# A change to a kernel

A Trainium2 kernel in raw Bass. Each change is traced through the code before it is run; then its result is given, and at the end why.

## The inputs

From the reference program:

~~~python
kernel_name = 'mk_audio_tower_d2_tok_audfeat768_r4_a696b9'
~~~

The reference program's inputs, by name, type and shape:

~~~text
x: float32 [64, 90, 750]
L0_tok_W: float32 [192, 1440]
L0_tok_b: float32 [192]
L0_attn_qkv_weight: float32 [576, 192]
L0_attn_qkv_bias: float32 [576]
L0_attn_proj_weight: float32 [192, 192]
L0_attn_proj_bias: float32 [192]
L0_ffn_gate_w: float32 [192, 4]
L0_ffn_gate_b: float32 [4]
L0_ffn_gate_center: float32 [4]
L0_ffn_w1: float32 [4, 192, 768]
L0_ffn_b1: float32 [4, 768]
L0_ffn_w2: float32 [4, 768, 192]
L0_ffn_b2: float32 [4, 192]
L1_attn_wq: float32 [192, 192]
L1_attn_bq: float32 [192]
L1_attn_wk: float32 [192, 192]
L1_attn_bk: float32 [192]
L1_attn_wv: float32 [192, 192]
L1_attn_bv: float32 [192]
L1_attn_w1: float32 [96, 12]
L1_attn_b1: float32 [96]
L1_attn_w2: float32 [12, 8]
L1_attn_b2: float32 [12]
L1_attn_w3: float32 [48, 1]
L1_attn_b3: float32 [48]
L1_attn_w4: float32 [12, 4]
L1_attn_b4: float32 [12]
L1_ffn_Wg: float32 [192, 8]
L1_ffn_bg: float32 [8]
L1_ffn_W1: float32 [8, 192, 768]
L1_ffn_b1: float32 [8, 768]
L1_ffn_W2: float32 [8, 768, 192]
L1_ffn_b2: float32 [8, 192]
~~~

## The kernel

This version passes the check below. Parts that the changes do not touch are left out, as marked.

~~~python
from contextlib import ExitStack
import concourse.bass as bass
from concourse import mybir
F32 = mybir.dt.float32
BF16 = mybir.dt.bfloat16
I32 = mybir.dt.int32
U32 = mybir.dt.uint32
ALU = mybir.AluOpType
ACT = mybir.ActivationFunctionType
AX = mybir.AxisListType
B, CH, T_IN = 64, 90, 750
PATCH, N = 16, 46
C = 192
CA, CB = C // 2, C // 2
TOK = B * N
GB = 8
G = B // GB
GT = GB * N
H, HD = 12, 16
PAIRS = H // 2
PB = PAIRS // 2
NN = 2 * N
# ... lines 23 to 33 left out
class Tower:
# ... lines 35 to 48 left out
    def constants(self):
        nc = self.nc
        with ExitStack() as ctx:
            made = self.semaphore(ctx, "const_made")
            block = ctx.enter_context(nc.Block())
            ident, head, pairsel = self.ident, self.head_mask, self.pair_rows
            @block.gpsimd
            def _(pool):
# ... lines 57 to 71 left out
                after(pool.affine_select(out=pairsel[:, :], in_=pairsel[:, :], compare_op=ALU.is_ge, fill=0.0,
                                         base=0, pattern=[[1, NN]], channel_multiplier=-N))
                after(pool.affine_select(out=pairsel[:, :], in_=pairsel[:, :], compare_op=ALU.is_ge, fill=0.0,
                                         base=N - 1, pattern=[[-1, NN]], channel_multiplier=N))
# ... lines 76 to 91 left out
    def embed(self):
        nc, inp, hT = self.nc, self.inp, self.hT
        x_d = inp["x"][:, :, 0:N * PATCH]
        with ExitStack() as ctx:
# ... lines 96 to 100 left out
            xs = [sb(f"x_group{i}", [96, GB, N * PATCH]) for i in range(2)]
# ... lines 102 to 113 left out
            def _(sp):
# ... lines 115 to 118 left out
                for s in range(2):
                    sp.dma_start(xs[s][0:CH, :, :], x_d[s * GB:(s + 1) * GB].rearrange("b c t -> c b t"))\
                      .then_inc(x_in[s], 16)
                with sp.Fori(0, G // 2 - 1) as i:
                    for s in range(2):
                        sp.wait_ge(y_done[s], i + 1)
                        sp.dma_start(xs[s][0:CH, :, :],
                                     x_d[bass.ds((i * 2 + 2 + s) * GB, GB)].rearrange("b c t -> c b t"))\
# ... lines 127 to 133 left out
            def _(pe):
# ... lines 135 to 144 left out
                with pe.Fori(0, G // 2) as i:
                    for s in range(2):
# ... lines 147 to 149 left out
                        for k in range(2):
                            cols, rows = seg(k)
                            for p in range(PATCH):
                                mm = pe.matmul(psY[s][k][0:rows, 0:GT], wT[:, p, cols],
                                               xs[s][:, :, p:N * PATCH:PATCH], start=(p == 0), stop=(p == PATCH - 1))
# ... lines 155 to 181 left out
    def layernorm(self, name):
        nc, hT, xT = self.nc, self.hT, self.xT
        with ExitStack() as ctx:
# ... lines 185 to 219 left out
            def _(dve):
# ... lines 221 to 224 left out
                with dve.Fori(0, G // 2) as i:
# ... lines 226 to 232 left out
                    for s in range(2):
# ... lines 234 to 236 left out
                        for k in range(2):
                            dve.tensor_tensor(xT[k][0:CA, bass.ds((i * 2 + s) * GT, GT)], cen[s][k][0:CA, :],
                                              inv[s][0:CA, :], ALU.mult).then_inc(normed[s], 1)
            @block.gpsimd
            def _(pool):
                for s in range(2):
                    pool.sem_inc(squared[s], 2)
                with pool.Fori(0, G // 2) as i:
                    for s in range(2):
                        pool.wait_ge(centred[s], i * 2 + 4)
                        pool.wait_ge(var[s], i + 1)
                        for k in range(2):
                            pool.tensor_tensor(sq[s][k][0:CA, :], cen[s][k][0:CA, :], cen[s][k][0:CA, :],
                                               ALU.mult).then_inc(squared[s], 1)
# ... lines 251 to 264 left out
    def attention0(self):
# ... lines 266 to 268 left out
        HALF = GB // 2
        with ExitStack() as ctx:
# ... lines 271 to 281 left out
            qT, kT = sb("qT", [96, 2, GT]), sb("kT", [96, 2, GT])
            qm = sb("q_masked", [96, 2, 3, GB, NN])
            v = sb("v", [96, GB, C])
            shifted = [sb(f"shifted{e}", [NN, 2, PAIRS, N]) for e in range(2)]
            top = [sb(f"top{e}", [NN, 2, PAIRS]) for e in range(2)]
            total = [sb(f"total{e}", [NN, 2, PAIRS]) for e in range(2)]
            inv_total = [sb(f"inv_total{e}", [NN, 2, PAIRS]) for e in range(2)]
# ... lines 289 to 297 left out
            kept = [sem(f"ring_kept{s}") for s in range(2)]
            xg_made, q_masked = sem("xg_made"), sem("q_masked")
            soft = [sem(f"soft_step{e}") for e in range(2)]
            raised = [sem(f"raised{e}") for e in range(2)]
            p_made = [sem(f"p_made{e}") for e in range(2)]
            p_turned = [sem(f"p_turned{k}") for k in range(2)]
            pT_made = [sem(f"pT_made{k}") for k in range(2)]
            pT_used = [sem(f"pT_used{k}") for k in range(2)]
            o_half, o_kept = sem("o_half"), sem("o_kept")
            block = ctx.enter_context(nc.Block())
            TURNED = 3
            QJOB, KJOB, VJOB, SJOB, PJOB = 0, 1, 2, 4, 8
            per = JOBS // 2
            slot_free = lambda i, job: i * per + job // 2 + 1
            job_full = lambda i, job: i * per + job // 2 + 1
            job_kept = lambda i, job: i * per + job // 2 + 2
            @block.sync
            def _(sp):
                sp.dma_start(w_nat[:, 0:6, :], inp["L0_attn_qkv_weight"].rearrange("(r e) c -> e r c", e=96)).then_inc(w_in, 16)
                sp.dma_start(w_nat[:, 6:8, :], inp["L0_attn_proj_weight"].rearrange("(r e) c -> e r c", e=96)).then_inc(w_in, 16)
                sp.dma_start(wT[1][96:97, 0:3, :], inp["L0_attn_qkv_bias"].rearrange("(a r c) -> a r c", a=1, r=3)).then_inc(rows_in, 16)
                sp.dma_start(wT[1][96:97, 3, :], inp["L0_attn_proj_bias"].rearrange("(a c) -> a c", a=1)).then_inc(rows_in, 16)
            @block.gpsimd
            def _(pool):
                pool.memset(v[:, :, :], 0.0).then_inc(zeroed, 1)
                for k in range(2):
                    pool.memset(pT[k][:, :, :], 0.0).then_inc(zeroed, 1)
                pool.wait_ge(zeroed, 3)
                pool.memset(oT[96:97, 1, :], 1.0).then_inc(zeroed, 1)
                pool.memset(xg[96:97, 1, :], 1.0).then_inc(zeroed, 1)
                pool.wait_ge(zeroed, 5)
                for s in range(2):
                    pool.sem_inc(kept[s], 1)
                pool.wait_ge(x_scaled, 2)
                with pool.Fori(0, G) as i:
                    for s in range(2):
# ... lines 334 to 347 stand in the diff
                for r in range(ROUNDS):
                    if r >= 2:
                        pe.wait_ge(wT_made, 2 * r - 2)
                    srcs = [w_nat[:, 2 * r + a, CA * k:CA * k + CA] for k in range(2) for a in range(2)]
                    self.turn_blocks(pe, psT[r % 2], srcs, 96).then_inc(w_turned, 1)
                pe.wait_ge(w_scaled, 2)
                pe.wait_ge(x_scaled, 2)
                pe.wait_ge(wT_made, 2 * ROUNDS)
                pe.wait_ge(rows_in, 32)
                pe.wait_ge(zeroed, 5)
                for k in range(2):
                    pe.sem_inc(p_turned[k], TURNED)
                    pe.sem_inc(pT_used[k], 1)
                with pe.Fori(0, G) as i:
                    def project(job, what, blocks):
                        pe.wait_ge(kept[job % 2], slot_free(i, job))
                        for j, m in enumerate(blocks):
                            for k in range(2):
                                r = CA + k
                                rhs = oT[0:r, k, :] if what == 3 else xT[k][0:r, bass.ds(i * GT, GT)]
                                mm = pe.matmul(ring[job % 2][0:CA, j, 0:GT], wT[k][0:r, what, CA * m:CA * m + CA], rhs,
                                               start=(k == 0), stop=(k == 1))
                        mm.then_inc(full[job % 2], 1)
                    project(QJOB, 0, [0, 1])
                    project(KJOB, 1, [0, 1])
                    pe.wait_ge(xg_made, i * 2 + 2)
                    for d in range(2):
                        job = VJOB + d
                        pe.wait_ge(kept[job % 2], slot_free(i, job))
                        for n in range(4):
                            b = 4 * d + n
                            for k in range(2):
                                r = CA + k
                                mm = pe.matmul(ring[job % 2][0:N, n // 2, C * (n % 2):C * (n % 2) + C],
                                               xg[0:r, k, N * b:N * b + N], wT[k][0:r, 2, :],
                                               start=(k == 0), stop=(k == 1))
                        mm.then_inc(full[job % 2], 1)
                    def scores(bb):
                        job = SJOB + bb
                        pe.wait_ge(kept[job % 2], slot_free(i, job))
                        for j in range(2):
                            b = 2 * bb + j
                            for pr in range(PAIRS):
                                mm = pe.matmul(ring[job % 2][0:NN, j, N * pr:N * pr + N], qm[:, pr // 3, pr % 3, b, :],
                                               kT[:, pr // 3, N * b:N * b + N], start=True, stop=True)
                        mm.then_inc(full[job % 2], 1)
                    pe.wait_ge(kept[KJOB % 2], job_kept(i, KJOB))
                    pe.wait_ge(q_masked, i * H + H)
                    for m in range(2):
                        pe.wait_ge(pT_made[m], i * GB + 1)
                    scores(0)
                    scores(1)
                    for b in range(GB):
# ... lines 401 to 404 left out
                        for k in range(2):
                            for r in range(3):
                                mm = pe.transpose(psT[k][0:N, NN * r:NN * r + NN],
# ... lines 408 to 413 left out
                        for k in range(2):
                            pe.wait_ge(pT_made[k], i * GB + b + 2)
# ... lines 416 to 424 left out
            def _(act):
# ... lines 426 to 434 left out
                with act.Fori(0, G) as i:
                    act.wait_ge(full[QJOB % 2], job_full(i, QJOB))
                    act.activation(qT[:, :, :], ring[QJOB % 2][0:CA, :, 0:GT], ACT.Copy, scale=HD ** -0.5)\
                       .then_inc(kept[QJOB % 2], 1)
                    for d in range(2):
                        job = VJOB + d
                        act.wait_ge(full[job % 2], job_full(i, job))
                        act.activation(v[0:N, 4 * d:4 * d + 4, :].rearrange("n (j a) c -> n j (a c)", j=2),
                                       ring[job % 2][0:N, :, 0:2 * C], ACT.Copy).then_inc(kept[job % 2], 1)
                    def raise_(bb):
                        act.wait_ge(kept[(SJOB + bb) % 2], job_kept(i, SJOB + bb))
# ... lines 446 to 449 left out
                    for b in range(GB):
                        for k in range(2):
                            act.wait_ge(p_turned[k], i * GB + b + 1 + TURNED)
                            act.wait_ge(pT_used[k], i * GB + b + 1)
                            act.activation(pT[k][0:N, :, :].rearrange("n r m -> n (r m)"), psT[k][0:N, 0:3 * NN], ACT.Copy)\
# ... lines 455 to 458 left out
            def _(dve):
                for k in range(2):
                    dve.tensor_reduce(gmax[:, k:k + 1], xT[k][0:CA, :], AX.X, ALU.max, apply_absolute_value=True)\
                       .then_inc(maxed, 1)
                for r in range(ROUNDS):
                    dve.wait_ge(w_turned, r + 1)
                    for k in range(2):
                        dve.tensor_copy(wT[k][0:CA, r, :], psT[r % 2][0:CA, C * k:C * k + C]).then_inc(wT_made, 1)
                dve.wait_ge(wT_made, 6)
                for k in range(2):
                    dve.tensor_reduce(wmax[:, k:k + 1], wT[k][0:CA, 0:3, :], AX.XY, ALU.max, apply_absolute_value=True)\
                       .then_inc(maxed, 1)
                dve.wait_ge(logs, 2)
                dve.tensor_scalar(expo[:, :], lnw[:, :], -0.65, None, ALU.mult).then_inc(scale_step, 1)
                dve.wait_ge(scale_step, 1)
                dve.scalar_tensor_tensor(out=expo[:, :], in0=lng[:, :], scalar=0.35, in1=expo[:, :], op0=ALU.mult,
                                         op1=ALU.add).then_inc(scale_step, 1)
                dve.wait_ge(raised2, 1)
                dve.tensor_scalar(pow2[:, :].bitcast(I32), raw[:, :].bitcast(I32), 0x7F800000, None, ALU.bitwise_and)\
                   .then_inc(scale_step, 1)
                dve.wait_ge(scale_step, 3)
                dve.tensor_tensor(above[:, :], raw[:, :], pow2[:, :], ALU.subtract).then_inc(scale_step, 1)
                dve.scalar_tensor_tensor(out=below[:, :], in0=pow2[:, :], scalar=2.0, in1=raw[:, :], op0=ALU.mult,
                                         op1=ALU.subtract).then_inc(scale_step, 1)
                dve.wait_ge(scale_step, 5)
                dve.tensor_tensor(up[:, :], above[:, :], below[:, :], ALU.is_gt).then_inc(scale_step, 1)
                dve.wait_ge(scale_step, 6)
                dve.scalar_tensor_tensor(out=scale[:, :], in0=up[:, :], scalar=1.0, in1=pow2[:, :], op0=ALU.add,
                                         op1=ALU.mult).then_inc(scale_step, 1)
                dve.wait_ge(scale_step, 7)
                dve.reciprocal(inv_scale[:, :], scale[:, :]).then_inc(scale_step, 1)
                for k in range(2):
                    dve.tensor_scalar(wT[k][0:CA, 0:3, :], wT[k][0:CA, 0:3, :], scale[:, k:k + 1], None, ALU.mult)\
                       .then_inc(w_scaled, 1)
                dve.wait_ge(scale_step, 8)
                for k in range(2):
                    dve.tensor_scalar(xT[k][0:CA, :], xT[k][0:CA, :], inv_scale[:, k:k + 1], None, ALU.mult)\
# ... lines 496 to 501 stand in the diff
                        e, job, n = bb % 2, SJOB + bb, (i * 2 + bb // 2) * 3
                        src = ring[job % 2][0:NN, :, 0:PAIRS * N].rearrange("m j (p n) -> m j p n", p=PAIRS)
                        dve.wait_ge(full[job % 2], job_full(i, job))
                        dve.wait_ge(p_turned[1], i * GB + 2 * bb + 1)
                        dve.tensor_reduce(top[e][:, :, :], src, AX.X, ALU.max).then_inc(soft[e], 1)
                        dve.wait_ge(soft[e], n + 1)
                        dve.tensor_tensor(shifted[e][:, :, :, :], src,
                                          top[e][:, :, :].rearrange("m j (p a) -> m j p a", a=1).to_broadcast([NN, 2, PAIRS, N]),
                                          ALU.subtract).then_inc(kept[job % 2], 1)
                    def normalise(bb):
                        e, n = bb % 2, (i * 2 + bb // 2) * 3
                        dve.wait_ge(raised[e], i * 2 + bb // 2 + 1)
                        dve.tensor_reduce(total[e][:, :, :], shifted[e][:, :, :, :], AX.X, ALU.add).then_inc(soft[e], 1)
                        dve.wait_ge(soft[e], n + 2)
                        dve.reciprocal(inv_total[e][:, :, :], total[e][:, :, :]).then_inc(soft[e], 1)
                        dve.wait_ge(soft[e], n + 3)
                        dve.tensor_tensor(shifted[e][:, :, :, :], shifted[e][:, :, :, :],
                                          inv_total[e][:, :, :].rearrange("m j (p a) -> m j p a", a=1).to_broadcast([NN, 2, PAIRS, N]),
                                          ALU.mult).then_inc(p_made[e], 1)
                    def keep_outputs(d):
                        for k in range(2):
                            src = psO[k][0:CA, 0:4 * NN].rearrange("c (b s n) -> c b s n", b=4, s=2)
                            dst = oT[0:CA, k, 4 * N * d:4 * N * d + 4 * N].rearrange("c (b n) -> c b n", b=4)
                            dve.wait_ge(pT_used[k], i * GB + 4 * d + 4 + 1)
                            dve.tensor_scalar(dst, src[:, :, 0, :], self.half_mask[0:CA, 0:1], None, ALU.mult)\
                               .then_inc(o_half, 1)
                            dve.wait_ge(o_half, i * 4 + 2 * d + k + 1)
                            dve.scalar_tensor_tensor(out=dst, in0=src[:, :, 1, :], scalar=self.half_mask[0:CA, 1:2],
                                                     in1=dst, op0=ALU.mult, op1=ALU.add).then_inc(o_kept, 1)
                    shift(0)
                    shift(1)
                    normalise(0)
                    shift(2)
                    normalise(1)
                    shift(3)
                    normalise(2)
# ... lines 538 to 540 left out
                    for m in range(2):
# ... lines 542 to 544 left out
                        dve.tensor_tensor(h_at, h_at, ring[job % 2][0:CA, 0, 0:GT], ALU.add).then_inc(kept[job % 2], 1)
    def attention1(self):
        nc, inp, hT, xT = self.nc, self.inp, self.hT, self.xT
        JOBS = 36
        QJOB, KJOB, VJOB, AJOB = 0, 2, 10, 12
        NC = 22
        W2, B2, W3, B3, W4, B4 = 0, 8, 9, 13, 17, 21
        HB = H // 2
        KR = 96 + HB
        HALF = 4
        with ExitStack() as ctx:
# ... lines 556 to 559 left out
            kmixT = [sb(f"kmixT{k}", [97, O1, C]) for k in range(2)]
            wide = sb("conv_wide", [NN, PAIRS, NC])
            kmix = sb("kmix", [KR, 2, GB, O1, N])
            qm = sb("q_masked", [KR, 2, 3, GB, NN])
            qT, xg = sb("qT", [96, 2, GT]), sb("xg", [97, 2, GT])
            v, aT = sb("v", [96, GB, C]), sb("aT", [96, GB, NN])
            ring = [ps(f"ring{s}", [128, 2, 512]) for s in range(2)]
            psT = [ps(f"turn{h}", [128, 512]) for h in range(2)]
            psO = ps("o", [128, 2, 512])
            self.attention1_weights(wT, kmixT, wide, kmix, qm, qT, xg, v, aT, ring, psT)
            maps = [sb(f"maps{s}", [NN, GB, O1, N]) for s in range(2)]
            mid = [sb(f"mid{s}", [NN, GB, N]) for s in range(2)]
            fine = [sb(f"fine{s}", [NN, O3, GT]) for s in range(2)]
            amap = [sb(f"amap{s}", [NN, GB, N]) for s in range(2)]
            full = [sem(f"ring_full{s}") for s in range(2)]
            kept = [sem(f"ring_kept{s}") for s in range(2)]
            xg_made, q_masked = sem("xg_made"), sem("q_masked")
            mid_step, mid_made = sem("mid_step"), sem("mid_made")
            fine_made = sem("fine_made")
            amap_step, amap_made = sem("amap_step"), sem("amap_made")
            turned = [sem(f"turned{h}") for h in range(2)]
            aT_made = [sem(f"aT_made{h}") for h in range(2)]
            o_done = [sem(f"o_done{h}") for h in range(2)]
            o_half, o_kept = sem("o_half"), sem("o_kept")
            block = ctx.enter_context(nc.Block())
            per = JOBS // 2
            slot_free = lambda i, job: i * per + job // 2 + 1
            job_full = lambda i, job: i * per + job // 2 + 1
            job_kept = lambda i, job: i * per + job // 2 + 2
            const = lambda p, c: wide[:, p, c:c + 1]
            @block.gpsimd
            def _(pool):
                for s in range(2):
                    pool.sem_inc(kept[s], 1)
                with pool.Fori(0, G) as i:
                    for s in range(2):
# ... lines 596 to 609 stand in the diff
                    pe.sem_inc(turned[h], 2)
                    pe.sem_inc(o_done[h], 1)
                with pe.Fori(0, G) as i:
                    x_at = bass.ds(i * GT, GT)
                    for m in range(2):
                        job = QJOB + m
                        pe.wait_ge(kept[job % 2], slot_free(i, job))
                        for k in range(2):
                            r = CA + k
                            mm = pe.matmul(ring[job % 2][0:CA, 0, 0:GT], wT[k][0:r, 0, CA * m:CA * m + CA],
                                           xT[k][0:r, x_at], start=(k == 0), stop=(k == 1))
                        mm.then_inc(full[job % 2], 1)
                    for o in range(O1):
                        job = KJOB + o
                        pe.wait_ge(kept[job % 2], slot_free(i, job))
                        for m in range(2):
                            for k in range(2):
                                r = CA + k
                                mm = pe.matmul(ring[job % 2][0:CA, m, 0:GT], kmixT[k][0:r, o, CA * m:CA * m + CA],
                                               xT[k][0:r, x_at], start=(k == 0), stop=(k == 1))
                        mm.then_inc(full[job % 2], 1)
                    pe.wait_ge(xg_made, i * 2 + 2)
                    for d in range(2):
                        job = VJOB + d
                        pe.wait_ge(kept[job % 2], slot_free(i, job))
                        for n in range(4):
                            b = 4 * d + n
                            for k in range(2):
                                r = CA + k
                                mm = pe.matmul(ring[job % 2][0:N, n // 2, C * (n % 2):C * (n % 2) + C],
                                               xg[0:r, k, N * b:N * b + N], wT[k][0:r, 1, :],
                                               start=(k == 0), stop=(k == 1))
                        mm.then_inc(full[job % 2], 1)
                    def first_maps(p, bb):
                        job = AJOB + 4 * p + bb
                        pe.wait_ge(kept[job % 2], slot_free(i, job))
                        for j in range(2):
                            b = 2 * bb + j
                            mm = pe.matmul(ring[job % 2][0:NN, j, 0:O1 * N], qm[:, p // 3, p % 3, b, :],
                                           kmix[:, p // 3, b, :, :], start=True, stop=True)
                        mm.then_inc(full[job % 2], 1)
                    def turn(p, product_first):
                        for h in range(2):
                            for b in range(4 * h, 4 * h + 4):
                                at = psT[h][0:N, NN * (b % 4):NN * (b % 4) + NN]
# ... lines 655 to 659 left out
                    def turn_waits(p):
                        pe.wait_ge(amap_made, i * PAIRS + p + 1 + 2)
                        for h in range(2):
                            pe.wait_ge(aT_made[h], i * PAIRS + p + 1)
                    def outputs(p):
# ... lines 665 to 667 left out
                        for h in range(2):
                            pe.wait_ge(aT_made[h], i * PAIRS + p + 2)
# ... lines 670 to 673 left out
                    for k in range(2):
                        pe.wait_ge(kept[k], job_kept(i, VJOB + k))
                    pe.wait_ge(q_masked, i * H + H)
                    for p in range(PAIRS):
# ... lines 678 to 687 left out
                    for p in (PAIRS - 2, PAIRS - 1):
# ... lines 689 to 692 left out
            def _(act):
                act.sem_inc(fine_made, 2 * O3)
                with act.Fori(0, G) as i:
                    for m in range(2):
                        job = QJOB + m
                        act.wait_ge(full[job % 2], job_full(i, job))
                        act.activation(qT[:, m, :], ring[job % 2][0:CA, 0, 0:GT], ACT.Copy, scale=C ** -0.5)\
                           .then_inc(kept[job % 2], 1)
                    for o in range(0, O1, 2):
                        job = KJOB + o
                        act.wait_ge(full[job % 2], job_full(i, job))
                        act.activation(kmix[0:CA, :, :, o, :], ring[job % 2][0:CA, :, 0:GT].rearrange("c k (b n) -> c k b n", b=GB),
                                       ACT.Copy).then_inc(kept[job % 2], 1)
                    for d in range(2):
                        job = VJOB + d
                        act.wait_ge(full[job % 2], job_full(i, job))
                        act.activation(v[0:N, 4 * d:4 * d + 4, :].rearrange("n (j a) c -> n j (a c)", j=2),
                                       ring[job % 2][0:N, :, 0:2 * C], ACT.Copy).then_inc(kept[job % 2], 1)
                    def third(p):
                        act.wait_ge(mid_made, i * PAIRS + p + 1 + 2)
                        act.wait_ge(amap_made, i * PAIRS + p + 1)
                        for j in range(O3):
                            act.activation(fine[p % 2][:, j, :], mid[p % 2][:, :, :].rearrange("m b n -> m (b n)"), ACT.Relu,
                                           bias=const(p, B3 + j), scale=const(p, W3 + j)).then_inc(fine_made, 1)
                    for p in range(PAIRS):
                        act.wait_ge(mid_made, i * PAIRS + p + 1)
                        for bb in range(4):
                            job = AJOB + 4 * p + bb
                            act.wait_ge(full[job % 2], job_full(i, job))
                            act.activation(maps[p % 2][:, 2 * bb:2 * bb + 2, :, :].rearrange("m j o n -> m j (o n)"),
                                           ring[job % 2][0:NN, :, 0:O1 * N], ACT.Relu).then_inc(kept[job % 2], 1)
                            if bb == 1 and p >= 1:
                                third(p - 1)
                    third(PAIRS - 1)
            @block.vector
            def _(dve):
                dve.sem_inc(mid_made, 2)
                dve.sem_inc(amap_made, 2)
                dve.sem_inc(o_kept, 2)
# ... lines 732 to 737 stand in the diff
                        dve.tensor_copy(kmix[0:CA, :, :, o, :], ring[job % 2][0:CA, :, 0:GT].rearrange("c k (b n) -> c k b n", b=GB))\
                           .then_inc(kept[job % 2], 1)
                    def second(p):
                        m = maps[p % 2]
                        for s in range(2):
                            dve.wait_ge(kept[s], job_kept(i, AJOB + 4 * p + 2 + s))
                        dve.wait_ge(fine_made, (i * PAIRS + p) * O3 + O3)
                        for o in range(O1):
                            n = (i * PAIRS + p) * (O1 - 1) + o
                            if o == 0:
                                ins = dve.tensor_scalar(mid[p % 2][:, :, :], m[:, :, 0, :], const(p, W2), const(p, B2), ALU.mult, ALU.add)
                            else:
                                dve.wait_ge(mid_step, n)
                                ins = dve.scalar_tensor_tensor(out=mid[p % 2][:, :, :], in0=m[:, :, o, :], scalar=const(p, W2 + o),
                                                               in1=mid[p % 2][:, :, :], op0=ALU.mult, op1=ALU.add)
                            ins.then_inc(mid_step if o < O1 - 1 else mid_made, 1)
                    def fourth(p):
                        f = fine[p % 2]
                        out = amap[p % 2][:, :, :].rearrange("m b n -> m (b n)")
                        dve.wait_ge(fine_made, (i * PAIRS + p) * O3 + O3 + 2 * O3)
                        dve.wait_ge(turned[1], i * PAIRS + p + 1)
                        for j in range(O3):
                            n = (i * PAIRS + p) * (O3 - 1) + j
                            if j == 0:
                                ins = dve.tensor_scalar(out, f[:, 0, :], const(p, W4), const(p, B4), ALU.mult, ALU.add)
                            else:
                                dve.wait_ge(amap_step, n)
                                ins = dve.scalar_tensor_tensor(out=out, in0=f[:, j, :], scalar=const(p, W4 + j), in1=out,
                                                               op0=ALU.mult, op1=ALU.add)
                            ins.then_inc(amap_step if j < O3 - 1 else amap_made, 1)
                    def keep_turned(p):
                        for h in range(2):
                            dve.wait_ge(turned[h], i * PAIRS + p + 1 + 2)
                            dve.wait_ge(o_done[h], i * PAIRS + p + 1)
                            dve.tensor_copy(aT[0:N, 4 * h:4 * h + 4, :].rearrange("n b m -> n (b m)"), psT[h][0:N, 0:4 * NN])\
                               .then_inc(aT_made[h], 1)
                    def keep_outputs(k):
                        for h in range(2):
                            src = psO[0:CA, h, 0:4 * NN].rearrange("c (b s n) -> c b s n", b=4, s=2)
                            dst = hT[k][0:CA, bass.ds(i * GT + h * (GT // 2), GT // 2)].rearrange("c (b n) -> c b n", b=4)
                            dve.wait_ge(o_done[h], i * PAIRS + 3 * k + 3 + 1)
                            dve.scalar_tensor_tensor(out=dst, in0=src[:, :, 0, :], scalar=self.half_mask[0:CA, 0:1], in1=dst,
                                                     op0=ALU.mult, op1=ALU.add).then_inc(o_half, 1)
                            dve.wait_ge(o_half, i * 4 + 2 * k + h + 1)
                            dve.scalar_tensor_tensor(out=dst, in0=src[:, :, 1, :], scalar=self.half_mask[0:CA, 1:2], in1=dst,
                                                     op0=ALU.mult, op1=ALU.add).then_inc(o_kept, 1)
                    for p in range(PAIRS):
                        if p == PAIRS - 1:
# ... lines 786 to 791 left out
                    keep_turned(PAIRS - 2)
                    fourth(PAIRS - 1)
                    keep_turned(PAIRS - 1)
                    keep_outputs(1)
    def attention1_weights(self, wT, kmixT, wide, kmix, qm, qT, xg, v, aT, ring, psT):
        nc, inp = self.nc, self.inp
        HB, KR = H // 2, 96 + H // 2
        NC = wide.shape[2]
        with ExitStack() as ctx:
# ... lines 801 to 806 left out
            conv = sb("conv", [2, PAIRS, NC])
            small = sb("small", [HB, 3, 96])
# ... lines 809 to 839 left out
            def _(pe):
# ... lines 841 to 846 left out
                pe.transpose(bank[0:HB, 0, 0:96], self.head_mask[0:96, 0:HB], self.ident[0:96, 0:96])
                for k in range(2):
                    mm = pe.transpose(bank[0:HB, 0, 96 + 96 * k:192 + 96 * k], w1_nat[:, HB * k:HB * k + HB], self.ident[0:96, 0:96])
# ... lines 850 to 855 left out
                pe.matmul(ring[1][0:NN, 0, 0:PAIRS * NC], self.pair_rows[:, :], conv[:, :, :], start=True, stop=True)\
# ... lines 857 to 869 left out
            def _(dve):
# ... lines 871 to 876 left out
                dve.tensor_copy(small[:, :, :].rearrange("h a e -> h (a e)"), ring[0][0:HB, 0, 0:288]).then_inc(small_made, 1)
# ... lines 878 to 880 left out
                dve.tensor_copy(wide[:, :, :].rearrange("m p c -> m (p c)"), ring[1][0:NN, 0, 0:PAIRS * NC]).then_inc(wide_made, 1)
                dve.wait_ge(spread_made, 1)
                dve.wait_ge(diag_made, 1)
                for k in range(2):
                    for o in range(O1):
                        ins = dve.tensor_tensor(mixer[:, k, o, :, :], spread[:, k, :, o:o + 1].to_broadcast([96, H, HD]),
                                                diag[:, :].rearrange("p (a d) -> p a d", a=1).to_broadcast([96, H, HD]), ALU.mult)
                        ins.then_inc(mixer_made, 1)
                dve.wait_ge(b1_in, 16)
                for k in range(2):
                    for b in range(GB):
                        dve.tensor_copy(kmix[96:KR, k, b, :, :],
                                        b1_rows[96:KR, k, :].rearrange("h (o n) -> h o n", n=1).to_broadcast([HB, O1, N])).then_inc(rows_made, 1)
                    for h in range(HB):
                        dve.tensor_copy(qm[96:KR, k, h // 2, :, :].rearrange("c b (s n) -> c b s n", s=2)[:, :, h % 2, :],
                                        self.ident[96:KR, 96 + h:97 + h].rearrange("c (b n) -> c b n", b=1).to_broadcast([HB, GB, N]))\
# ... lines 897 to 923 left out
    def route(self, name, E, TOPK, tiles, gate_w, gate_b, centre, pos, weight, expert_of, h_rows, sorted_x, loads):
# ... lines 925 to 927 left out
        S = len(sources)
        with ExitStack() as ctx:
# ... lines 930 to 954 left out
            psP, psC = ps("before", [128, 512]), ps("counts", [128, 512])
# ... lines 956 to 966 left out
            def _(sp):
# ... lines 968 to 972 left out
                sp.dma_start(sorted_x.rearrange("(t p) c -> p t c", p=128),
                             self.zeros[:, :].rearrange("p (t c) -> p t c", t=1).to_broadcast([128, tiles, C])).then_inc(cleared, 16)
# ... lines 975 to 1054 left out
            def _(dve):
# ... lines 1056 to 1061 left out
                over_e = lambda m: m[:, :].rearrange("p (j a) -> p j a", a=1).to_broadcast([128, RT, E])
                over_j = lambda m: m[:, :].rearrange("p (a e) -> p a e", a=1).to_broadcast([128, RT, E])
# ... lines 1064 to 1085 left out
                for t in range(TOPK):
                    step(dve.tensor_reduce(best[t][:, :], score[:, :, :], AX.X, ALU.max))
                    step(dve.tensor_tensor(work[:, :, :], score[:, :, :], over_e(best[t]), ALU.is_equal))
                    step(dve.tensor_tensor(work[:, :, :], work[:, :, :], over_j(e_code), ALU.mult))
                    step(dve.tensor_reduce(code[:, :], work[:, :, :], AX.X, ALU.min))
                    step(dve.tensor_tensor(pick[t][:, :, :], over_e(code), over_j(e_code), ALU.is_equal))
                    step(dve.tensor_tensor(pick[t][:, :, :], pick[t][:, :, :],
                                           self.row_valid[:, :, :].rearrange("p g (q a) -> p (g q) a", a=1).to_broadcast([128, RT, E]),
                                           ALU.mult))
                    if t < TOPK - 1:
                        step(dve.scalar_tensor_tensor(out=score[:, :, :], in0=pick[t][:, :, :], scalar=-3.0e38,
                                                      in1=score[:, :, :], op0=ALU.mult, op1=ALU.add))
                if TOPK == 2:
# ... lines 1099 to 1103 left out
                    step(dve.tensor_tensor(weight[1][:, :], weight[1][:, :], weight[0][:, :], ALU.mult))
# ... lines 1105 to 1129 left out
                step(dve.tensor_scalar(starts[:, :], starts[:, :], 128.0, None, ALU.mult))
# ... lines 1131 to 1133 left out
                for t in range(TOPK):
                    step(dve.tensor_tensor(work[:, :, :], row_of[:, :, :], pick[t][:, :, :], ALU.mult))
# ... lines 1136 to 1139 left out
                step(dve.tensor_tensor(passed[:, :, :], t_index[:, :].rearrange("p (t a) -> p t a", a=1).to_broadcast(in_t),
                                       end[:, :].rearrange("p (a e) -> p a e", a=1).to_broadcast(in_t), ALU.is_ge))
                step(dve.tensor_reduce(count_of[:, :], passed[:, :, :], AX.X, ALU.add))
                step(dve.tensor_scalar(expert_of[:, :], count_of[:, :], float(E - 1), None, ALU.min))
    def run_experts(self, name, E, tiles, func, w1, w2, b2, expert_of, weights_in, sorted_x, sorted_y):
        nc = self.nc
        BODY = (tiles - 2) // 2
        with ExitStack() as ctx:
# ... lines 1148 to 1199 left out
            def _(pe):
                def turn_x(n, s):
                    pe.wait_ge(x_in[s], n * 16 + 16)
                    for k in range(2):
                        mm = pe.transpose(psX[0:CA, s, 128 * k:128 * k + 128], x_in_buf[s][:, CA * k:CA * k + CA], self.ident[:, :])
                    mm.then_inc(x_turned[s], 1)
                def expert(n, s):
                    return pe.value_load(expert_of[0:1, bass.ds(n * 2 + s, 1)], min_val=0, max_val=E - 1)
                def first_product(n, s):
                    e = expert(n, s)
                    pe.wait_ge(x_kept[s], n + 1)
                    for half in range(2):
                        for k in range(2):
                            r = CA + k
                            mm = pe.matmul(psH[s][:, half, 0:F // 2], xt[s][0:r, k, :],
                                           w1[k][0:r, :, :].rearrange("c e f -> c (e f)")[:, bass.ds(e * F + half * (F // 2), F // 2)],
                                           start=(k == 0), stop=(k == 1))
                    mm.then_inc(h_done[s], 1)
                def turn_hidden(n, s):
                    pe.wait_ge(h_kept[s], n + 1)
                    for q in range(FC):
                        mm = pe.transpose(psT[:, q // 3, 128 * (q % 3):128 * (q % 3) + 128], hid[s][:, 128 * q:128 * q + 128],
                                          self.ident[:, :])
                    mm.then_inc(t_done[s], 1)
                def second_product(n, s):
                    e = expert(n, s)
                    pe.wait_ge(y_kept[1 - s], n + 1 + s)
                    pe.wait_ge(t_kept[s], n + 1)
                    for q in range(FC):
                        pe.matmul(psY[:, s, 0:C], hidT[:, q, :],
                                  w2[:, :, :, :].rearrange("p e q c -> p (e q c)")[:, bass.ds(e * (FC * C) + q * C, C)],
                                  start=(q == 0), stop=False)
                    pe.matmul(psY[:, s, 0:C], self.ones[0:1, 0:128], b2[:, :, :].rearrange("a e c -> a (e c)")[:, bass.ds(e * C, C)],
                              start=False, stop=True).then_inc(y_done[s], 1)
                pe.wait_ge(weights_in, 16 * (4 + E))
                pe.wait_ge(ones_made, 2)
                turn_x(0, 0)
                pe.wait_ge(x_kept[0], 1)
# ... lines 1238 to 1253 stand in the diff
                def step(n, s):
                    act.wait_ge(h_done[s], n + 1)
                    act.activation(hid[s][:, :].rearrange("p (a f) -> p a f", a=2), psH[s][:, :, 0:F // 2], func).then_inc(h_kept[s], 1)
                over_tiles(act, 0, step, tiles // 2, tiles)
            @block.vector
            def _(dve):
                def keep_x(n, s):
                    dve.wait_ge(x_turned[s], n + 1)
                    dve.tensor_copy(xt[s][0:CA, :, :], psX[0:CA, s, :].rearrange("c (k p) -> c k p", k=2)).then_inc(x_kept[s], 1)
                def keep_hidden(n, s):
                    dve.wait_ge(t_done[s], n + 1)
                    dve.tensor_copy(hidT[:, :, :].rearrange("f (a q) p -> f a (q p)", a=2), psT[:, :, 0:384]).then_inc(t_kept[s], 1)
                def keep_y(n, s):
                    dve.wait_ge(y_done[s], n + 1)
                    dve.wait_ge(y_out[s], n * 16 + 16)
                    dve.tensor_copy(y[s][:, :], psY[:, s, 0:C]).then_inc(y_kept[s], 1)
                for s in range(2):
                    dve.sem_inc(y_kept[s], 1)
                    dve.sem_inc(y_out[s], 16)
                keep_x(0, 0)
                keep_x(0, 1)
                def step(n, s):
                    keep_hidden(n, s)
                    keep_x(n + 1, s)
                    keep_y(n, s)
                over_tiles(dve, 0, step, BODY, tiles - 2)
                for t in range(tiles - 2, tiles):
                    keep_hidden(t // 2, t % 2)
                    keep_y(t // 2, t % 2)
    def gather(self, name, TOPK, pos, weight, h_rows, sorted_y):
        nc, hT = self.nc, self.hT
        with ExitStack() as ctx:
            sb = lambda n, shape, dt=F32: ctx.enter_context(nc.sbuf_tensor(f"{name}_{n}", shape, dt))
            sem = lambda n: self.semaphore(ctx, f"{name}_{n}")
            got = [sb(f"got{t}", [128, RT, C]) for t in range(TOPK)]
            psG = [ctx.enter_context(nc.psum_tensor(f"{name}_back{s}", [128, 512], F32)) for s in range(2)]
            back = [sem(f"back{s}") for s in range(2)]
# ... lines 1291 to 1325 left out
            else:
                @block.vector
                def _(dve):
                    for j in range(RT):
# ... lines 1330 to 1332 left out
                        dve.scalar_tensor_tensor(out=got[0][0:r, j, :], in0=got[0][0:r, j, :], scalar=weight[0][0:r, j:j + 1],
                                                 in1=h_rows[0:r, j, :], op0=ALU.mult, op1=ALU.add).then_inc(mixed, 1)
                        if j >= 1:
# ... lines 1336 to 1338 left out
                            dve.scalar_tensor_tensor(out=got[1][0:rf, finish, :], in0=got[1][0:rf, finish, :],
                                                     scalar=weight[1][0:rf, finish:finish + 1],
                                                     in1=got[0][0:rf, finish, :], op0=ALU.mult, op1=ALU.add).then_inc(summed, 1)
                    dve.wait_ge(mixed, RT)
                    dve.scalar_tensor_tensor(out=got[1][0:ROWS[2], RT - 1, :], in0=got[1][0:ROWS[2], RT - 1, :],
                                             scalar=weight[1][0:ROWS[2], RT - 1:RT],
                                             in1=got[0][0:ROWS[2], RT - 1, :], op0=ALU.mult, op1=ALU.add).then_inc(summed, 1)
# ... lines 1346 to 1354 left out
def build(nc, inp, out):
    with ExitStack() as ctx:
# ... lines 1357 to 1365 left out
        t.head_mask = sb("head_mask", [128, 8])
# ... lines 1367 to 1392 left out
def kernel(**inputs):
# ... lines 1394 to 1403 left out
    out = nc.dram_tensor("out_0", (B, N, C), F32, kind="ExternalOutput").ap()
# ... lines 1405 to 1407 left out
~~~

## The check

Each version is built for the chip and then run in the instruction-level simulator with its race detector on. The run must end, and the outputs must be finite and agree with the reference within bounds. A version can fail by a data race, a semaphore race, a deadlock, NaN or inf, wrong values, a read of memory that it has not written, or a refusal by the build. The simulator fills memory that was never written with NaN and refuses most reads of bytes that still belong to an earlier tile.

## Change 1, to the kernel above

~~~diff
--- before.py
+++ after.py
@@ -334,14 +334,6 @@
                         pool.wait_ge(kept[s], i * per + 1)
                     for k in range(2):
                         pool.tensor_copy(xg[0:CA, k, :], xT[k][0:CA, bass.ds(i * GT, GT)]).then_inc(xg_made, 1)
-                    pool.wait_ge(kept[QJOB % 2], job_kept(i, QJOB))
-                    for k in range(2):
-                        for h in range(PAIRS):
-                            pool.tensor_tensor(
-                                qm[:, k, h // 2, :, :].rearrange("c b (s n) -> c b s n", s=2)[:, :, h % 2, :],
-                                qT[:, k, :].rearrange("c (b n) -> c b n", b=GB),
-                                self.head_mask[0:96, h:h + 1].rearrange("c (b n) -> c b n", b=1)
-                                    .to_broadcast([96, GB, N]), ALU.mult).then_inc(q_masked, 1)
             @block.tensor
             def _(pe):
                 pe.wait_ge(w_in, 32)
@@ -496,6 +488,13 @@
                        .then_inc(x_scaled, 1)
                 dve.sem_inc(o_kept, 2)
                 with dve.Fori(0, G) as i:
+                    dve.wait_ge(kept[QJOB % 2], job_kept(i, QJOB))
+                    for k in range(2):
+                        for h in range(PAIRS):
+                            dve.tensor_scalar(
+                                qm[:, k, h // 2, :, :].rearrange("c b (s n) -> c b s n", s=2)[:, :, h % 2, :],
+                                qT[:, k, :].rearrange("c (b n) -> c b n", b=GB), self.head_mask[0:96, h:h + 1], None,
+                                ALU.mult).then_inc(q_masked, 1)
                     dve.wait_ge(full[KJOB % 2], job_full(i, KJOB))
                     dve.tensor_copy(kT[:, :, :], ring[KJOB % 2][0:CA, :, 0:GT]).then_inc(kept[KJOB % 2], 1)
                     def shift(bb):
@@ -596,14 +595,6 @@
                         pool.wait_ge(kept[s], i * per + 1)
                     for k in range(2):
                         pool.tensor_copy(xg[0:CA, k, :], xT[k][0:CA, bass.ds(i * GT, GT)]).then_inc(xg_made, 1)
-                    for k in range(2):
-                        pool.wait_ge(kept[(QJOB + k) % 2], job_kept(i, QJOB + k))
-                        for h in range(HB):
-                            pool.tensor_tensor(
-                                qm[0:CA, k, h // 2, :, :].rearrange("c b (s n) -> c b s n", s=2)[:, :, h % 2, :],
-                                qT[:, k, :].rearrange("c (b n) -> c b n", b=GB),
-                                self.head_mask[0:96, h:h + 1].rearrange("c (b n) -> c b n", b=1)
-                                    .to_broadcast([96, GB, N]), ALU.mult).then_inc(q_masked, 1)
             @block.tensor
             def _(pe):
                 for h in range(2):
@@ -732,6 +723,13 @@
                 for h in range(2):
                     dve.sem_inc(aT_made[h], 1)
                 with dve.Fori(0, G) as i:
+                    for k in range(2):
+                        dve.wait_ge(kept[(QJOB + k) % 2], job_kept(i, QJOB + k))
+                        for h in range(HB):
+                            dve.tensor_scalar(
+                                qm[0:CA, k, h // 2, :, :].rearrange("c b (s n) -> c b s n", s=2)[:, :, h % 2, :],
+                                qT[:, k, :].rearrange("c (b n) -> c b n", b=GB), self.head_mask[0:96, h:h + 1], None,
+                                ALU.mult).then_inc(q_masked, 1)
                     for o in range(1, O1, 2):
                         job = KJOB + o
                         dve.wait_ge(full[job % 2], job_full(i, job))
@@ -1238,16 +1236,16 @@
                 turn_x(0, 1)
                 first_product(0, 0)
                 def step(n, s):
-                    first_product(n + s, 1 - s)
                     turn_hidden(n, s)
                     turn_x(n + 1, s)
+                    first_product(n + s, 1 - s)
                     second_product(n, s)
                 over_tiles(pe, 0, step, BODY, tiles - 2)
                 for t in range(tiles - 2, tiles):
                     n, s = t // 2, t % 2
+                    turn_hidden(n, s)
                     if t + 1 < tiles:
                         first_product(n + s, 1 - s)
-                    turn_hidden(n, s)
                     second_product(n, s)
             @block.scalar
             def _(act):
~~~

### Trace

1. The diff, hunk by hunk.
   - attention0, Pool: loses the `kept[QJOB % 2]` wait and twelve masked products qT × head_mask → qm, each incrementing `q_masked`.
   - attention0, DVE: gains that wait and twelve `tensor_scalar` at the top of the loop, before the kT copy.
   - attention1, Pool: loses two `kept` waits and twelve products into `qm[0:CA]`.
   - attention1, DVE: gains them before the odd K jobs.
   - run_experts, PE: `first_product(n + s, 1 - s)` moves behind `turn_hidden` and `turn_x` in `step`, and behind `turn_hidden` in the tail. It touches psH, psT, psX, `x_kept`, `h_kept`, `x_turned`.

2. New operands. `tensor_scalar` takes qT as [96, 8, 16], the output slice as [96, 8, 16], and `head_mask[0:96, h:h + 1]` as a [96, 1] pointer scalar. head_mask is [128, 8] and h reaches 5. All start at partition 0 in SBUF, so there is no differing quadrant. The arithmetic is the same product. Every half (h % 2) and group (h // 2) is still written, so qm is complete over its 96 rows. In attention1 rows 96:KR still come from the `dve.tensor_copy(qm[96:KR, ...])` lines.

3. attention0 counts. The job constants (PJOB 8, two P jobs) give 10 jobs, so per = 5. At i=0, `kept[0]` is 1 from Pool; PE's Q job waits for 1, ACT's copy makes 2, and DVE waits for 2. At i=3 the wait is 17: 1 + 15 + 1. At i=7 it is 37. The next increment of kept[0] is job 2, also ACT's and behind the Q copy, so no foreign increment supplies the awaited value. `q_masked` gets 12 per trip, and PE waits for 12, 48, 96 at i=0, 3, 7.

4. Can DVE overwrite qm while PE still reads trip i-1's scores? In trip i-1 DVE's `shift` waited on `full` for jobs 4 to 7, which are the four readers. Closed for qm. Can ACT overwrite qT under DVE's read? ACT's next Q copy needs PE's next Q job, behind PE's `q_masked, i * H + H`, which needs all twelve DVE products. Closed.

5. Is there a cycle in attention0? DVE waits on ACT's Q copy, which needs PE's Q job, which needs job 8 of the last trip, which DVE already kept. PE's job 3 needs DVE's K copy, which now follows the masks and needs nothing from job 3. No cycle. Pool's xg copy keeps `kept[s] >= i*5+1` for both slots. That puts it after all V matmuls of the last trip, so the removed wait protected only qT and qm.

6. attention1, per = 18. At i=0 DVE waits `kept[0] >= 2` and `kept[1] >= 2`; at i=4 both 74; at i=7 both 128. Each is reached by ACT's Q copy. The next increment of kept[1] is DVE's own job 3, later in its program. The qm readers of the last trip are covered by `second(5)`, which waited on `kept` for jobs 34 and 35. Those values follow every `first_maps`. qT is again covered through `q_masked`. DVE's last work in a trip needs only PE and ACT work of that same trip, so no cycle forms.

7. run_experts: sizes first. `psX[0:CA, s, :].rearrange("c (k p) -> c k p", k=2)` goes into xt, whose p is 128 tokens. One s slice is therefore 256 fp32 = 1024 bytes, and two slices are 2048 bytes: one PSUM bank if placed on a bank boundary. The declaration is in left-out lines. The prologue agrees with a shared bank: PE puts `pe.wait_ge(x_kept[0], 1)` between `turn_x(0, 0)` and `turn_x(0, 1)`, although they write different halves.

8. Other buffers under the new order. psT: `turn_hidden` of tile t follows `second_product` of t-1, which waited on `t_kept`. psH[1-s]: ACT's read of tile t-1 was awaited by that tile's `turn_hidden`. psX[s] itself: tile t's `keep_x` was awaited by tile t's `first_product` in the previous step. The tail has no `turn_x`, and ACT's hidden copy of tile t depends on a `first_product` issued one step before. These close.

9. Does anything order DVE's read of psX[1-s] before PE's `turn_x(n+1, s)`? In the old order, `first_product(n + s, 1 - s)` waited `x_kept[1-s] >= n+s+1` immediately before `turn_x`. That was the other half's read. In the new order:
   - step(0,0): `turn_hidden(0,0)` waits `h_kept[0] >= 1`, then `turn_x(1,0)` waits `x_in[0] >= 32` and writes psX half 0. DVE's `keep_x(0, 1)` reads half 1 once `x_turned[1] >= 1`. The wait `x_kept[1] >= 1` now comes after the write.
   - step(0,1): `turn_x(1,1)` writes half 1; `keep_x(1, 0)` reads half 0. `x_kept[0] >= 2` comes later.
   - middle, step(3,0): `turn_x(4,0)` against `keep_x(3,1)`, with `x_kept[1] >= 4` only afterwards. The last body step has the same form.

10. Could another wait imply it? `h_kept` comes from ACT, which waits only on `h_done`. The preceding `second_product` waits on `t_kept` of t-1, and DVE increments that just before issuing `keep_x(t+1)`. Its `y_kept` wait concerns tile t-2, also before that read. `x_in` comes from the SP reload of buffer s; its waits are left out, but in step(0,0) refilling slot s needs slot s's own transpose, not the read of the other half. No printed line orders the pair.

11. The accesses are PE writes and a DVE read on partitions 0:96 of one bank. The Trainium skill's PSUM page states that a TensorE write and a VectorE read in the same bank and quadrant at once raise a collision even at disjoint columns, and that the guard must be by bank and quadrant, not address. This pair now lacks that guard in step(0,0).

12. Weighing: both mask moves hold by counts and by PE's `q_masked` wait. The expert reordering leaves data values intact but drops the bank ordering on psX at the first step. The expected first failure is a PSUM bank race between `turn_x` and `keep_x`. The remaining uncertainty is the left-out psX declaration, SP's reload waits and whether the detector needs real overlap in time.

Verdict before the run: it fails with a data race (chance of passing: 12 in 100).

### Result

The version failed with a data race.

~~~text
PsumBankConflict: PSUM bank conflict (core 0): PE WRITE(ffn0_ps_x_turned) and the earlier DVE READ(ffn0_ps_x_turned) both use PSUM bank 0, partitions 0-31, and nothing orders them: the earlier instruction is DVE instruction #523 and engine PE is only synchronized with DVE instructions through #522.
Prior Instruction I-2337 : DVE TensorCopy wait:S[ffn0_x_turned1]>=1 out=[dt.float32@ffn0_xt1_set:[[256, 96], [1, 256]]] in=[dt.float32@ffn0_ps_x_turned_set+256:[[512, 96], [1, 256]]]  update:S[ffn0_x_kept1]++1
Current Instruction I-1935 :  PE Matmult wait:S[ffn0_x_in0]>=R[PE_tmp_1932] out=[dt.float32@ffn0_ps_x_turned_set:[[512, 96], [1, 128]]] in=[dt.float32@ident_set:[[128, 128], [1, 128]], dt.float32@ffn0_x_tile0_set:[[192, 128], [1, 96]]] start_tensor_calc=True stop_tensor_calc=True is_transpose=True tile_size=(128, 128) tile_position=(0, 0) 
~~~

## Trying a fix

Step 9 already finds this fault. The PE write gated by `ffn0_x_in0` is `turn_x(1, 0)`. The DVE read, instruction #523, offset 256, is `keep_x(0, 1)`, and PE is synchronized only through #522. The repair supplies `x_kept[1 - s] >= n + s + 1` before every body `turn_x`.

~~~diff
--- before.py
+++ after.py
@@ -1238,4 +1238,5 @@
                 def step(n, s):
                     turn_hidden(n, s)
+                    pe.wait_ge(x_kept[1 - s], n + s + 1)
                     turn_x(n + 1, s)
                     first_product(n + s, 1 - s)
~~~

The wait orders `keep_x` of tile t+1 before the transposes of tile t+2, in both experts' calls. DVE reaches that read after `keep_hidden` of t-1, whose transposes PE has already issued, so no cycle forms. The next increment of the same semaphore needs a later `turn_x`. The tail writes no psX. The main risk is a second fault in attention1, which may not have run yet, but its counts close. Chance of passing: 91 in 100.

The patched version passed the check.

The run confirms that the added wait orders DVE's read before `turn_x`; the patched version was not run on a chip. The patch cures the fault and keeps the whole reordering. It gives up only the overlap of `turn_x` with that read, and in the body steps the equal wait in `first_product` becomes redundant; the tail still needs it. "both experts' calls" in the forecast guesses at left-out lines. The mask moves passed with it, not tested alone.

## Why change 1 failed

The deciding rule is the one in the Trainium skill's PSUM page: guard by bank and quadrant, not by address. Before the change, the completion wait `pe.wait_ge(x_kept[s], n + 1)` inside `first_product(n + s, 1 - s)` stood ahead of `turn_x(n + 1, s)` and protected it. That page measured colliding readers getting mostly wrong data, so on a chip `keep_x` could read wrong values whenever the two accesses overlap in time.

The trace in hindsight. The verdict was right, and step 9 decided it, with steps 7, 10 and 11 behind it. One detail in step 9 is false: the old wait did not stand "immediately before `turn_x`", since `turn_hidden(n, s)` lay between; the order still held. Step 2 gives qT and its output slice as "[96, 8, 16]", but `N` is 46, so both are [96, 8, 46]; its conclusion is unaffected. Step 7 rested on a left-out psX declaration, and the message settles it. Step 10 left SP's reload waits open; the message shows that they do not order this pair in step(0,0). Step 3 rested on 10 jobs, inferred because `JOBS` is not printed there. The patched version keeps both mask moves and passes, which agrees with what steps 2 to 6 conclude.

To carry over. When a step of any engine is reordered, list each wait inside the moved call and ask which later reads and writes relied on it, including accesses to other columns of a PSUM bank that another engine is using.
